# A change to a kernel

A Trainium2 kernel in raw Bass. Each change is traced through the code before it is run; then its result is given, and at the end why.

## The inputs

The reference program's inputs, by name, type and shape:

~~~text
x: float32 [8, 256, 512]
ctx_2048: float32 [8, 256, 512]
L0_xattn_Wq: float32 [512, 512]
L0_xattn_Wk: float32 [128, 512]
L0_xattn_Wv: float32 [128, 512]
L0_xattn_Wfc: float32 [512, 512]
L0_xattn_bfc: float32 [512]
L0_ffn_gate_w: float32 [32, 512]
L0_ffn_Wg: float32 [32, 512, 192]
L0_ffn_Wu: float32 [32, 512, 192]
L0_ffn_Wd: float32 [32, 192, 512]
L0_ffn_cWg: float32 [16, 512, 128]
L0_ffn_cWu: float32 [16, 512, 128]
L0_ffn_cWd: float32 [16, 128, 512]
~~~

## The kernel

This version passes the check below. Parts that the changes do not touch are left out, as marked.

~~~python
from contextlib import ExitStack
import concourse.bass as bass
from concourse import mybir
ALU = mybir.AluOpType
ACT = mybir.ActivationFunctionType
AX = mybir.AxisListType
F32 = mybir.dt.float32
I32 = mybir.dt.int32
U32 = mybir.dt.uint32
BF16 = mybir.dt.bfloat16
F16 = mybir.dt.float16
P = 128
D = 512
C = D // P
NB, S = 8, 256
TT = S // P
NT = NB * TT
H, G, DH = 32, 8, 16
J = H // 2
EPS = 1e-5
DMA = 16
ROWS_QK = 6 * DH
ROWS_ST = ROWS_QK + 2
PLACES = 6
# ... lines 25 to 35 left out
def attention(nc, x_in, ctx_in, wq, wk, wv, wfc, bfc, xs, ident, new, out, xd, kept, xd_stored, gw, gate_w,
              gw_loaded):
    with ExitStack() as ctx:
        sb = lambda n, s, d: ctx.enter_context(nc.sbuf_tensor(n, s, d))
        ps = lambda n, s: ctx.enter_context(nc.psum_tensor(n, s, F32))
        sem = lambda n: ctx.enter_context(nc.semaphore(n))
        Wq, Wfc = sb("Wq", [P, C, D], F32), sb("Wfc", [P, C, D], F32)
        Wk, Wv = sb("Wk", [P, C, P], F32), sb("Wv", [P, C, P], F32)
        Bfc = sb("Bfc", [P, D], F32)
# ... lines 45 to 50 left out
        xn = sb("xn", [P, TT, D], F32)
# ... lines 52 to 64 left out
        o = [sb(f"o{i}", [P, TT, D], F32) for i in range(2)]
        oT = [sb(f"oT{i}", [P, C, P], F32) for i in range(2)]
        s1 = [ps(f"s1{i}", [P, TT, S]) for i in range(2)]
        stp = [ps(f"stp{i}", [P, TT, S]) for i in range(STP)]
        ov = ps("ov", [P, 2, S])
        side, turn = ps("side", [P, 512]), ps("turn", [P, 512])
        turn_cols = turn[:, :].rearrange("p (c t) -> p c t", c=C)
# ... lines 72 to 76 left out
        w_loaded, passed = sem("a_loaded"), sem("passed")
        wk_loaded, wv_loaded, wq_loaded = sem("wk_loaded"), sem("wv_loaded"), sem("wq_loaded")
        GROUPS = tuple(zip(X_BEGINS, X_BEGINS[1:] + (NT,)))
        x_loaded = [sem(f"x_loaded{n}") for n in range(len(GROUPS))]
# ... lines 81 to 85 left out
        xt_full, qp_full, k_full, v_full, mt_full = (sem(n) for n in ("xt_full", "qp_full", "k_full", "v_full", "mt_full"))
        ot_full, fc_full, ovt_full = sem("ot_full"), sem("fc_full"), sem("ovt_full")
        xt_empty, qp_empty, k_empty, v_empty = sem("xt_empty"), sem("qp_empty"), sem("k_empty"), sem("v_empty")
# ... lines 89 to 121 left out
        def _(sp):
            def load_x(k):
                t0, t1 = GROUPS[k]
                sp.dma_start(xs[:, t0:t1, :], xv[:, t0:t1, :]).then_inc(x_loaded[k], DMA)
# ... lines 126 to 135 left out
            def stack_k0():
                for n, ready in ((0, k_hi), (1, k_mid), (2, k_lo)):
                    sp.wait_ge(ready, 1)
                    for at in ROWS_OF_K[n]:
                        dst = kst[0][at:ROWS_QK:PLACES, :, :].rearrange("p g t -> p (g t)")
                        sp.dma_start(dst, k3[0][:, n, :]).then_inc(k_stacked, DMA)
            def stack_q0(c):
                for n, ready in ((0, q0_hi), (1, q0_mid), (2, q0_lo)):
                    sp.wait_ge(ready, c + 1)
                    for at in ROWS_OF_Q[n]:
                        dst = qst[0][at:ROWS_QK:PLACES, c::C, :]
                        sp.dma_start(dst, q0_parts(c)[n]).then_inc(q0_stacked[c], DMA)
            def stack_q(b, n):
# ... lines 149 to 151 left out
                for at in ROWS_OF_Q[n]:
                    dst = qst[b % 2][at:ROWS_QK:PLACES, :, :].rearrange("p h t -> p (h t)")
                    sp.dma_start(dst, q3[b % 2][:, n, :]).then_inc(q_stacked, DMA)
            def stack_k(b, n):
                sp.wait_ge((k_hi, k_mid, k_lo)[n], b + 1)
                for at in ROWS_OF_K[n]:
                    dst = kst[b % 2][at:ROWS_QK:PLACES, :, :].rearrange("p g t -> p (g t)")
                    sp.dma_start(dst, k3[b % 2][:, n, :]).then_inc(k_stacked, DMA)
# ... lines 160 to 163 left out
            def stack_max(n):
                b, c = n // NC, n % NC
                sp.wait_ge(mt_empty, n + 1)
                for l in range(2):
                    for t in range(TT):
                        dst = qst[b % 2][ROWS_QK + l:ROWS_QK + l + 1, c::C, t * P:(t + 1) * P]
                        sp.dma_start(dst, nm[n % 2][t * G:(t + 1) * G, l, :]).then_inc(m_ready[n % 2], DMA)
# ... lines 171 to 173 left out
            def store_normal(tile):
                sp.wait_ge(new_normal, tile + 1)
                sp.dma_start(xd[tile * P:(tile + 1) * P, 0:D], xs[:, tile, :]).then_inc(xd_stored, DMA)
# ... lines 177 to 214 left out
        def _(pool):
            pool.memset(ident[:, :], 0.0).then_inc(ident_ready, 1)
            pool.wait_ge(ident_ready, 1)
            pool.affine_select(out=ident[:, :], in_=ident[:, :], compare_op=ALU.not_equal, fill=1.0, base=0,
# ... lines 219 to 256 left out
        def _(act):
            def deviations(b):
# ... lines 259 to 262 left out
                act.activation(root[:, ts], lnv[:, ts], ACT.Exp, scale=-0.5).then_inc(root_ready, 1)
            def new_deviations(b):
# ... lines 265 to 268 left out
                act.activation(root_new[:, ts], ln_new[:, ts], ACT.Exp, scale=-0.5).then_inc(new_root, 1)
            def x0_evac(t):
                act.wait_ge(xt_full, t + 1)
                act.copy(xnT[:, :, t * P:(t + 1) * P], x0_ps[t].rearrange("p (c t) -> p c t", c=C)).then_inc(xt_empty, 1)
            def x_evac(b, t):
                act.wait_ge(xt_full, b * TT + t + 1)
                act.copy(xnT[:, :, t * P:(t + 1) * P], turn_cols).then_inc(xt_empty, 1)
            def k_first(b):
# ... lines 277 to 279 left out
                act.copy(k3[b % 2][:, 0, :], turn[:, 0:S]).then_inc(k_hi, 1)
            def v_evac(b):
# ... lines 282 to 284 left out
                act.copy(vx[b % 2][:, :, :, 0:DH], side[:, 0:S].rearrange("p (t g d) -> p t g d", t=TT, g=G))\
                   .then_inc(v_empty, 1)
            def q0_first(c):
                act.wait_ge(q0_full, c + 1)
                act.copy(q0_parts(c)[0], q0_ps[c]).then_inc(q0_hi, 1)
            def q_first(b, n):
# ... lines 291 to 296 left out
                act.copy(q_parts(b, n)[0], side[:, :]).then_inc(q_hi, 1)
            def ov_evac(b, p):
# ... lines 299 to 302 left out
                act.copy(xo[pair % 2][:, :, :], ov[:, :, :]).then_inc(ov_empty, 1)
            def o_evac(b, t):
# ... lines 305 to 307 left out
                act.copy(oT[t][:, :, :], turn_cols).then_inc(ot_empty, 1)
            def exponentials(b, j):
# ... lines 310 to 312 left out
                for r in range(2):
                    n = b * H + 2 * j + r
                    act.wait_ge(st_ready, n + 1)
                    act.activation(pt[g % 2][:, 2 * (j % 2) + r, :, :], stp[n % STP][:, :, :], ACT.Exp,
                                   scale=DH ** -0.5).then_inc(exp_done, 1)
# ... lines 318 to 327 left out
            x_evac(1, 0)
            x_evac(1, 1)
            deviations(2)
            q_first(1, 0)
            for b in range(NB):
                for j in range(J):
# ... lines 334 to 336 left out
                    if j == 0 and b < NB - 2:
                        x_evac(b + 2, 0)
# ... lines 339 to 342 left out
                    if j == 2 and b < NB - 2:
                        x_evac(b + 2, 1)
# ... lines 345 to 362 left out
        def _(dve):
# ... lines 364 to 367 left out
            def moments(b):
                if b * TT in X_BEGINS:
                    dve.wait_ge(x_loaded[X_BEGINS.index(b * TT)], DMA)
# ... lines 371 to 376 left out
            def refine(b):
                ts = slice(b * TT, b * TT + TT)
                dve.wait_ge(root_ready, b + 1)
                dve.scalar_tensor_tensor(fix[:, 0, ts], mv[:, ts, 1], EPS, root[:, ts], ALU.add,
                                         ALU.mult).then_inc(fixed, 1)
                dve.wait_ge(fixed, 2 * b + 1)
                dve.scalar_tensor_tensor(fix[:, 1, ts], fix[:, 0, ts], -0.5, root[:, ts], ALU.mult,
                                         ALU.mult).then_inc(fixed, 1)
                dve.wait_ge(fixed, 2 * b + 2)
                dve.scalar_tensor_tensor(rstd[:, ts], fix[:, 1, ts], 1.5, root[:, ts], ALU.add,
                                         ALU.mult).then_inc(rstd_ready, 1)
                dve.wait_ge(rstd_ready, b + 1)
            def normalise(b, t):
                tile = b * TT + t
                if tile >= 2:
                    dve.wait_ge(xt_full, tile - 1)
                dve.tensor_scalar(xn[:, t, :], xs[:, tile, :], mv[:, tile, 0:1], rstd[:, tile:tile + 1],
                                  ALU.subtract, ALU.mult).then_inc(xn_ready, 1)
            def k_split(b):
# ... lines 396 to 398 left out
                dve.tensor_tensor(kres[:, :], turn[:, 0:S], k3[b % 2][:, 0, :], ALU.subtract).then_inc(k_empty, 1)
# ... lines 400 to 422 left out
            def split_max(n):
# ... lines 424 to 426 left out
                dve.tensor_scalar(nm[n % 2][:, 0, :], turn[0:4 * CH, 0:P], -1.0, None, ALU.mult).then_inc(mt_step, 1)
                dve.wait_ge(mt_step, n + 1)
                dve.scalar_tensor_tensor(nm[n % 2][:, 1, :], turn[0:4 * CH, 0:P], -1.0, nm[n % 2][:, 0, :],
                                         ALU.mult, ALU.subtract).then_inc(mt_empty, 1)
            def weigh(b, p):
# ... lines 432 to 435 left out
                v = turn[:, :].rearrange("p (k e) -> p k e", e=VW)
                dve.reciprocal(rec[pair % 2][:, :, :], v[:, :, DH:DH + 1]).then_inc(rec_done, 1)
                dve.wait_ge(rec_done, pair + 1)
                dst = o[b % 2][:, :, :].rearrange("p t (g c d) -> p t g c d", c=C, d=DH)[:, :, :, p, :]
                dve.tensor_tensor(dst, v[:, :, 0:DH].rearrange("p (t k) d -> p t k d", t=TT),
                                  rec[pair % 2][:, :, :].rearrange("p (t k) d -> p t k d", t=TT)
                                  .broadcast_to([P, TT, 2 * C, DH]), ALU.mult).then_inc(ovt_empty, 1)
# ... lines 443 to 454 left out
            def new_refine(b):
                ts = slice(new_tiles(b)[0], new_tiles(b)[-1] + 1)
                dve.wait_ge(new_root, b)
                dve.scalar_tensor_tensor(fix_new[:, 0, ts], mv_new[:, ts, 1], EPS, root_new[:, ts], ALU.add,
                                         ALU.mult).then_inc(new_fixed, 1)
                dve.wait_ge(new_fixed, 2 * b - 1)
                dve.scalar_tensor_tensor(fix_new[:, 1, ts], fix_new[:, 0, ts], -0.5, root_new[:, ts], ALU.mult,
                                         ALU.mult).then_inc(new_fixed, 1)
                dve.wait_ge(new_fixed, 2 * b)
                dve.scalar_tensor_tensor(rstd_new[:, ts], fix_new[:, 1, ts], 1.5, root_new[:, ts], ALU.add,
                                         ALU.mult).then_inc(new_rstd, 1)
                dve.wait_ge(new_rstd, b)
            def new_normalise(tile):
                dve.wait_ge(kept[tile % 2], (tile // 2 + 1) * DMA)
                dve.tensor_scalar(xs[:, tile, :], xs[:, tile, :], mv_new[:, tile, 0:1], rstd_new[:, tile:tile + 1],
                                  ALU.subtract, ALU.mult).then_inc(new_normal, 1)
# ... lines 471 to 539 left out
        def _(pe):
            def transpose_x0(t):
                pe.wait_ge(xn_ready, t + 1)
                for c in range(C):
                    m = pe.transpose(x0_ps[t][:, c * P:(c + 1) * P], xn[:, t, c * P:(c + 1) * P], ident[:, :])
                m.then_inc(xt_full, 1)
            def transpose_x(b, t):
                pe.wait_ge(xn_ready, b * TT + t + 1)
                for c in range(C):
                    m = pe.transpose(turn[:, c * P:(c + 1) * P], xn[:, t, c * P:(c + 1) * P], ident[:, :])
                m.then_inc(xt_full, 1)
# ... lines 551 to 554 left out
            def project_q(b, n, parts):
                if 0 in parts:
                    pe.wait_ge(xt_empty, b * TT + TT)
# ... lines 558 to 563 left out
            def project_k(b):
                pe.wait_ge(c_loaded[b % 2], (b // 2 + 1) * DMA)
                for c in range(C):
                    m = pe.matmul(turn[:, 0:S], Wk[:, c, :], ctxT[b % 2][:, c, :], start=(c == 0), stop=(c == C - 1))
# ... lines 568 to 615 left out
            def transpose_max(n):
                pe.wait_ge(max_done, (n + 1) * 2 * CH)
                pe.transpose(turn[:, 0:P], mx[n % 2][:, :], ident[:, :]).then_inc(mt_full, 1)
            def transpose_values(b, p):
                pair = b * C + p
                pe.wait_ge(ov_empty, pair + 1)
                for t in range(TT):
                    for i in range(2):
                        m = pe.transpose(turn[:, (2 * t + i) * P:(2 * t + i + 1) * P],
                                         xo[pair % 2][:, i, t * P:(t + 1) * P], ident[:, :])
                m.then_inc(ovt_full, 1)
            def transpose_o(b, t):
                for c in range(C):
                    m = pe.transpose(turn[:, c * P:(c + 1) * P], o[b % 2][:, t, c * P:(c + 1) * P], ident[:, :])
# ... lines 630 to 639 left out
            def side_items(b, j):
# ... lines 641 to 649 left out
                if j == 1:
# ... lines 651 to 657 left out
                    if b:
                        if b < NB - 2:
                            pe.wait_ge(xt_empty, (b + 2) * TT + 1)
# ... lines 661 to 663 left out
                if j == 2:
                    if b < NB - 2:
                        if b:
                            pe.wait_ge(mt_empty, b * NC + 2)
                        else:
                            pe.wait_ge(xt_empty, 2 * TT + 1)
# ... lines 670 to 672 left out
                    if b == 0:
                        pe.wait_ge(xt_empty, 3 * TT)
                        transpose_max(chunk_at(0, j))
                if j == 3:
                    if b:
                        if b < NB - 2:
                            pe.wait_ge(xt_empty, (b + 2) * TT + TT)
# ... lines 680 to 759 left out
            for _ in range(20):
                pe.transpose(turn[:, 0:P], ident[:, :], ident[:, :])
# ... lines 762 to 766 left out
            pe.wait_ge(xt_empty, TT)
# ... lines 768 to 773 left out
            for j in range(CH):
                scores_for_max(0, j)
                if j == 0:
                    pe.wait_ge(k_empty, 1)
                    project_k(1)
                if j == 1:
                    pe.wait_ge(k_empty, 2)
                    transpose_x(1, 0)
                if j == 2:
                    pe.wait_ge(xt_empty, TT + 1)
                    transpose_x(1, 1)
            pe.wait_ge(v_empty, 1)
            project_q(1, 0, range(C // 2))
            pe.wait_ge(xt_empty, 2 * TT)
            transpose_max(0)
            project_q(1, 0, range(C // 2, 2 * C))
            for j in range(CH, ENTRY):
                scores_for_max(0, j)
            pe.wait_ge(kst_ready, 1)
            for b in range(NB):
                for j in range(J):
                    scores(b, j)
                    side_items(b, j)
                    if j not in VALUES_FIRST:
                        for b1, j1 in maxima_of(b, j):
                            scores_for_max(b1, j1)
                    if j == 0 and b:
                        values(b - 1, G - 1)
                    elif j and j % 2 == 0:
                        values(b, j // 2 - 1)
                    late_items(b, j)
                    if j in VALUES_FIRST:
                        for b1, j1 in maxima_of(b, j):
                            scores_for_max(b1, j1)
                    last_items(b, j)
            values(NB - 1, G - 1)
            pe.wait_ge(ovt_empty, NB * C - 1)
            transpose_values(NB - 1, 3)
            pe.wait_ge(ovt_empty, NB * C)
            transpose_o(NB - 1, 0)
            pe.wait_ge(fc_empty, (NB - 1) * TT)
            project_out(NB - 1, 0, range(C))
            pe.wait_ge(ot_empty, NB * TT - 1)
            transpose_o(NB - 1, 1)
            pe.wait_ge(fc_empty, NB * TT - 1)
            project_out(NB - 1, 1, range(C))
E_, K_ = 32, 4
TILE = P
NS = (NT * P * K_) // TILE + E_
IL, IS = 192, 128
# ... lines 824 to 829 stand in the diff
LATE = 2 * NB - 5
GT = 4
NG = NT // GT
XW = D + E_
def load_expert(sp, wts, W, loaded, i, p):
    e = i * NW + p
    sp.dma_start(W[:, p, :], wts[bass.ds(e, 1)].rearrange("e p n -> (e p) n")).then_inc(loaded[p], DMA)
def route(nc, gw, gw_loaded, xs, ident, new, xd, out, tabs, wts, W, w_loaded, kept, xd_stored):
    tok, dst, slot_e, slot_buf, cum_i, turns = tabs
    with ExitStack() as ctx:
        sb = lambda n, s, d: ctx.enter_context(nc.sbuf_tensor(n, s, d))
        ps = lambda n, s: ctx.enter_context(nc.psum_tensor(n, s, F32))
        sem = lambda n: ctx.enter_context(nc.semaphore(n))
        st, mv, rstd = new
        eps = sb("r_eps", [P, 1], F32)
        ln, root, fix = sb("r_ln", [P, NT], F32), sb("r_root", [P, NT], F32), sb("r_fix", [P, 2, NT], F32)
        xl = sb("xl", [P, NT - LATE, D], F32)
        xnT = [sb(f"r_xnT{i}", [P, C, GT * P], F32) for i in range(2)]
        parts = [sb(f"parts{i}", [P, GT * P], F32) for i in range(2)]
        ident4 = sb("ident4", [P, E_], F32)
        lg = sb("lg", [P, NT, E_], F32)
        top, idx = sb("top", [P, NT, 8], F32), sb("idx", [P, NT, 8], U32)
        d4, e4 = sb("d4", [P, NT, K_], F32), sb("e4", [P, NT, K_], F32)
        s4, r4 = sb("s4", [P, NT, 1], F32), sb("r4", [P, NT, 1], F32)
        idf = sb("idf", [P, NT, K_], F32)
        w4 = sb("w4", [P, NT, K_], F32)
        wx = sb("wx", [P, GT, K_, E_], F32)
        wa, wb = sb("wa", [P, GT, E_], F32), sb("wb", [P, GT, E_], F32)
        wrow = sb("wrow", [P, NT, E_], F32)
        zeros = sb("r_zeros", [P, D], F32)
        iota_e = sb("iota_e", [P, E_], F32)
        iota_s = sb("iota_s", [P, NS], F32)
        iota_r = sb("iota_r", [P, P], F16)
        iota_q = sb("iota_q", [P, NS], F16)
        none = sb("none", [P, 1], F32)
        number, minus = sb("number", [P, NT], F32), sb("minus", [P, NT], F32)
        away = [sb(f"away{i}", [P, K_, P], F16) for i in range(2)]
        oh = sb("oh", [P, NT, K_, E_], F32)
        pr = sb("pr", [P, NT, K_, E_], F32)
        m1, m2 = sb("m1", [P, GT, E_], F32), sb("m2", [P, GT, E_], F32)
        mask = sb("mask", [P, NT, E_], BF16)
        upper = sb("upper", [P, P], BF16)
        ones = sb("ones", [P, P], BF16)
        up, n_tiles = sb("up", [P, E_], I32), sb("n_tiles", [P, E_], I32)
        sl, cum, base, zero = (sb(n, [P, E_], F32) for n in ("sl", "cum", "base", "zero"))
        placef = sb("placef", [P, NT, K_], F32)
        place, ri, ji = (sb(n, [P, NT, K_], I32) for n in ("place", "ri", "ji"))
        rf, jf, bf, qf = (sb(n, [P, NT, K_], F32) for n in ("rf", "jf", "bf", "qf"))
        end_x, end = sb("end_x", [E_, E_], F32), sb("end", [E_, 1], F32)
        past = sb("past", [E_, NS], BF16)
        sef = sb("sef", [P, NS], F32)
        rown = sb("rown", [P, NT, K_, P], F16)
        ohq = sb("ohq", [P, NT, K_, NS], F16)
        more = sb("more", [P, 1], I32)
        tabf, empty, far = sb("tabf", [P, NS], F32), sb("empty", [P, NS], F32), sb("far", [P, NS], F32)
        xt_ps = [ps(f"r_xt{i}", [P, 512]) for i in range(2)]
        part_ps = [ps(f"part_ps{i}", [P, GT * P]) for i in range(2)]
        lg_ps = ps("r_lg", [P, NT, E_])
        pos_ps, cnt_ps, tab_ps = ps("pos_ps", [P, 512]), ps("cnt_ps", [P, 512]), ps("tab_ps", [P, 512])
# ... lines 889 to 896 left out
        xt_full, xt_empty = sem("r_xtf"), sem("r_xte")
# ... lines 898 to 906 left out
        def _(sp):
            load_expert(sp, wts, W, w_loaded, 0, 0)
            for t in range(LATE, NT):
                sp.wait_ge(late_ready, t - LATE + 1)
                sp.dma_start(xd[t * P:(t + 1) * P, 0:D], xl[:, t - LATE, :]).then_inc(xd_stored, DMA)
# ... lines 912 to 921 left out
        def _(pool):
# ... lines 923 to 932 left out
            pool.iota(iota_s[:, :], [[1, NS]], 0, 0, allow_small_or_imprecise_dtypes=True)
            pool.iota(iota_q[:, :], [[1, NS]], 0, 0, allow_small_or_imprecise_dtypes=True)
            pool.iota(none[:, :], [[0, 1]], NT * P + 1, 1, allow_small_or_imprecise_dtypes=True).then_inc(iotas, 1)
            for g in range(NG):
                pool.wait_ge(w4_ready, g + 1)
                pool.tensor_tensor(wx[:, :, :, :].rearrange("p t k e -> p (t k) e"),
                                   oh[:, of(g), :, :].rearrange("p t k e -> p (t k) e"),
                                   w4[:, of(g), :].rearrange("p t k -> p (t k)").unsqueeze(2)
                                   .broadcast_to([P, GT * K_, E_]), ALU.mult).then_inc(w_step, 1)
# ... lines 942 to 948 left out
        def _(act):
            def x_evac(t):
                act.wait_ge(xt_full, t + 1)
                if t // GT >= 2:
                    act.wait_ge(part_full, t // GT - 1)
                act.copy(xnT[t // GT % 2][:, :, t % GT * P:(t % GT + 1) * P],
                         xt_ps[t % 2][:, :].rearrange("p (c t) -> p c t", c=C)).then_inc(xt_empty, 1)
            def parts_evac(g):
# ... lines 957 to 959 left out
                act.copy(parts[g % 2][:, :], part_ps[g % 2][:, :]).then_inc(part_ready, 1)
            def lg_evac(g):
                act.wait_ge(lg_full, g + 1)
                act.copy(lg[:, of(g), :], lg_ps[:, of(g), :]).then_inc(lg_ready, 1)
# ... lines 964 to 966 left out
            def rows(g):
                act.wait_ge(rf_ready, g + 1)
                for t in range(g * GT, (g + 1) * GT):
# ... lines 970 to 973 left out
                    act.activation(rown[:, t, :, :], away[t % 2][:, :, :], ACT.Relu, bias=number[:, t:t + 1],
                                   scale=minus[:, t:t + 1]).then_inc(rown_ready, 1)
            act.preload_act_table_set("natural_log_exp_and_others")
            x_evac(0)
            x_evac(1)
# ... lines 979 to 981 left out
            act.activation(root[:, LATE:NT], ln[:, LATE:NT], ACT.Exp, scale=-0.5).then_inc(root_ready, 1)
            for t in range(2, GT + 2):
                x_evac(t)
            for g in range(NG - 1):
                parts_evac(g)
                x_evac((g + 1) * GT + 2)
                lg_evac(g)
                x_evac((g + 1) * GT + 3)
                if g < NG - 2:
                    x_evac((g + 2) * GT)
                    x_evac((g + 2) * GT + 1)
# ... lines 993 to 1003 left out
            act.dma_start(xd[:, D:D + E_].rearrange("(t p) e -> p t e", p=P), wrow[:, :, :]).then_inc(w_stored, DMA)
            rows(NG - 1)
        @block.tensor
        def _(pe):
            def transpose(t):
                if t >= LATE:
                    pe.wait_ge(late_ready, t - LATE + 1)
                if t >= 2:
                    pe.wait_ge(xt_empty, t - 1)
                x = xs[:, t, :] if t < LATE else xl[:, t - LATE, :]
                for c in range(C):
                    m = pe.transpose(xt_ps[t % 2][:, c * P:(c + 1) * P], x[:, c * P:(c + 1) * P], ident[:, :])
                m.then_inc(xt_full, 1)
            def partial_logits(g):
                pe.wait_ge(xt_empty, (g + 1) * GT)
# ... lines 1019 to 1063 left out
            pe.matmul(cnt_ps[:, E_:E_ + NS], ones[0:E_, :], past[:, :], start=True, stop=True).then_inc(ends_full, 1)
            for t in range(NT):
                pe.wait_ge(rown_ready, t + 1)
                pe.wait_ge(ohq_ready, t + 1)
                for k in range(K_):
                    m = pe.matmul(tab_ps[:, 0:NS], rown[:, t, k, :], ohq[:, t, k, :], start=(t == 0 and k == 0),
                                  stop=(t == NT - 1 and k == K_ - 1))
            m.then_inc(tab_full, 1)
        @block.vector
        def _(dve):
            made = [0]
            def done(ins):
                made[0] += 1
                ins.then_inc(step, 1)
                dve.wait_ge(step, made[0])
            def largest(g):
                ts = range(g * GT, (g + 1) * GT)
                dve.wait_ge(lg_ready, g + 1)
                for t in ts:
                    s = dve.max(top[:, t, :], lg[:, t, :])
                done(s)
                for t in ts:
                    s = dve.max_index(idx[:, t, :], top[:, t, :], lg[:, t, :])
                done(s)
                dve.tensor_tensor(d4[:, of(g), :], top[:, of(g), 0:K_], top[:, of(g), 0:1].broadcast_to([P, GT, K_]),
                                  ALU.subtract).then_inc(d4_ready, 1)
                done(dve.tensor_copy(idf[:, of(g), :], idx[:, of(g), 0:K_]))
                done(dve.tensor_tensor(oh[:, of(g), :, :].rearrange("p t k e -> p (t k) e"),
                                       iota_e[:, :].unsqueeze(1).broadcast_to([P, GT * K_, E_]),
                                       idf[:, of(g), :].rearrange("p t k -> p (t k)").unsqueeze(2)
                                       .broadcast_to([P, GT * K_, E_]), ALU.is_equal))
                dve.tensor_tensor(m1[:, :, :], oh[:, of(g), 0, :], oh[:, of(g), 1, :], ALU.add)
                done(dve.tensor_tensor(m2[:, :, :], oh[:, of(g), 2, :], oh[:, of(g), 3, :], ALU.add))
                dve.tensor_tensor(mask[:, of(g), :], m1[:, :, :], m2[:, :, :], ALU.add).then_inc(mask_ready, 1)
            def weights(g):
                dve.wait_ge(e4_ready, g + 1)
                done(dve.tensor_reduce(s4[:, of(g), :], e4[:, of(g), :], AX.X, ALU.add))
                done(dve.reciprocal(r4[:, of(g), :], s4[:, of(g), :]))
                dve.tensor_tensor(w4[:, of(g), :], e4[:, of(g), :], r4[:, of(g), :].broadcast_to([P, GT, K_]),
                                  ALU.mult).then_inc(w4_ready, 1)
            def rows(g):
                dve.wait_ge(pos_full, g + 1)
                done(dve.tensor_tensor(pr[:, of(g), :, :], oh[:, of(g), :, :],
                                       pos_of(g).unsqueeze(2).broadcast_to([P, GT, K_, E_]), ALU.mult))
                done(dve.tensor_reduce(placef[:, of(g), :], pr[:, of(g), :, :], AX.X, ALU.add))
                done(dve.tensor_copy(place[:, of(g), :], placef[:, of(g), :]))
                done(dve.tensor_scalar(ri[:, of(g), :], place[:, of(g), :], P - 1, None, ALU.bitwise_and))
                dve.tensor_scalar(rf[:, of(g), :], ri[:, of(g), :], -1.0, None, ALU.mult).then_inc(rf_ready, 1)
            dve.memset(eps[:, :], EPS)
            for t in range(LATE, NT):
                s = dve.bn_aggr(mv[:, t, :], st[:, t, :])
# ... lines 1115 to 1123 stand in the diff
            done(dve.scalar_tensor_tensor(fix[:, 1, late], fix[:, 0, late], -0.5, root[:, late], ALU.mult, ALU.mult))
            done(dve.scalar_tensor_tensor(rstd[:, late], fix[:, 1, late], 1.5, root[:, late], ALU.add, ALU.mult))
            for t in range(LATE, NT):
                dve.tensor_scalar(xl[:, t - LATE, :], xs[:, t, :], mv[:, t, 0:1], rstd[:, t:t + 1], ALU.subtract,
                                  ALU.mult).then_inc(late_ready, 1)
            dve.wait_ge(iotas, 2)
            dve.tensor_scalar(minus[:, :], number[:, :], -1.0, None, ALU.mult).then_inc(minus_ready, 1)
            largest(0)
            for g in range(1, NG):
                largest(g)
                weights(g - 1)
                if g < NG - 1:
                    rows(g - 1)
            dve.wait_ge(cnt_full, 1)
            done(dve.tensor_scalar(up[:, :], cnt_ps[:, 0:E_], float(TILE - 1), None, ALU.add))
            done(dve.tensor_scalar(n_tiles[:, :], up[:, :], TILE.bit_length() - 1, None, ALU.arith_shift_right))
            done(dve.tensor_scalar(sl[:, :], n_tiles[:, :], 1.0, None, ALU.max))
            done(dve.tensor_tensor_scan(cum[:, :], sl[:, :], zero[:, :], 0.0, ALU.add, ALU.add))
            dve.tensor_tensor(base[:, :], cum[:, :], sl[:, :], ALU.subtract)
            done(dve.tensor_tensor(end_x[:, :], cum[0:E_, :], ident[0:E_, 0:E_], ALU.mult))
            done(dve.tensor_reduce(end[:, :], end_x[:, :], AX.X, ALU.add))
            dve.tensor_scalar(past[:, :], iota_s[0:E_, :], end[:, :], None, ALU.is_ge).then_inc(ends_ready, 1)
            weights(NG - 1)
            rows(NG - 2)
            rows(NG - 1)
            for k in range(K_):
                s = dve.tensor_tensor(pr[:, :, k, :], oh[:, :, k, :], base[:, :].unsqueeze(1).broadcast_to([P, NT, E_]),
                                      ALU.mult)
            dve.tensor_scalar(ji[:, :, :], place[:, :, :], 7, None, ALU.arith_shift_right)
            done(s)
            done(dve.tensor_reduce(bf[:, :, :], pr[:, :, :, :], AX.X, ALU.add))
            done(dve.tensor_copy(jf[:, :, :], ji[:, :, :]))
            done(dve.tensor_tensor(qf[:, :, :], bf[:, :, :], jf[:, :, :], ALU.add))
            for t in range(NT):
                dve.tensor_tensor(ohq[:, t, :, :], iota_q[:, :].unsqueeze(1).broadcast_to([P, K_, NS]),
                                  qf[:, t, :].unsqueeze(2).broadcast_to([P, K_, NS]), ALU.is_equal).then_inc(ohq_ready, 1)
            done(dve.tensor_copy(cum_i[:, :], cum[:, :]))
            done(dve.tensor_scalar(more[:, :], cum_i[:, E_ - 1:E_], 1, None, ALU.add))
            done(dve.tensor_scalar(turns[:, 0:1], more[:, :], 1, None, ALU.arith_shift_right))
            dve.tensor_scalar(turns[:, 1:2], turns[:, 0:1], 2, 2, ALU.mult, ALU.subtract)
            dve.wait_ge(ends_full, 1)
            done(dve.tensor_scalar(sef[:, :], cnt_ps[:, E_:E_ + NS], float(E_ - 1), None, ALU.min))
            done(dve.tensor_copy(slot_e[:, 0:NS], sef[:, :]))
            dve.tensor_scalar(slot_buf[:, 0:NS], slot_e[:, 0:NS], NW - 1, None, ALU.bitwise_and)
            dve.wait_ge(tab_full, 1)
            done(dve.tensor_copy(tabf[:, :], tab_ps[:, 0:NS]))
            done(dve.tensor_scalar(empty[:, :], tabf[:, :], 0.0, none[:, :], ALU.is_equal, ALU.mult))
            dve.tensor_scalar(tok[:, 0:NS], tabf[:, :], 1.0, 1.0, ALU.max, ALU.subtract)
            done(dve.tensor_tensor(far[:, :], tabf[:, :], empty[:, :], ALU.add))
            done(dve.tensor_scalar(dst[:, :], far[:, :], 1.0, None, ALU.subtract))
def experts(nc, ident, xd, out, tabs, wts, W, w_loaded):
    tok, dst, slot_e, slot_buf, cum_i, turns = tabs
    with ExitStack() as ctx:
        sb = lambda n, s, d: ctx.enter_context(nc.sbuf_tensor(n, s, d))
        ps = lambda n, s: ctx.enter_context(nc.psum_tensor(n, s, F32))
        sem = lambda n: ctx.enter_context(nc.semaphore(n))
# ... lines 1180 to 1203 stand in the diff
                sp.wait_ge(w_loaded[p], i * DMA + DMA)
                sp.sem_inc(experts_ready, 1)
            for p in range(NW - 1):
                arrived(0, p)
            with sp.Fori(1, E_ // NW) as i:
                for p in range(NW):
                    last = sp.value_load(cum_i[0:1, bass.ds(i * NW + p - NW, 1)], min_val=1, max_val=NS)
                    sp.wait_ge(slots_done, last)
                    load_expert(sp, wts, W, w_loaded, i, p)
                    arrived(i if p else i - 1, (p - 1) % NW)
            arrived(E_ // NW - 1, NW - 1)
        def count(eng):
            return (eng.value_load(turns[0:1, 0:1], min_val=E_ // 2, max_val=NS // 2),
                    eng.value_load(turns[0:1, 1:2], min_val=E_ - 2, max_val=NS - 2))
        @block.gpsimd
# ... lines 1219 to 1226 stand in the diff
                pool.indirect_dma_start(xg[p][:, :], None, xd[:, :], bass.IndirectOffsetOnAxis(idx[p][:, :], 0))\
                    .then_inc(x_loaded[p], DMA)
            def add(s, p):
                pool.tensor_copy(yidx[p][:, :], dst[:, bass.ds(s, 1)]).then_inc(yi_ready, 1)
                pool.wait_ge(yi_ready, s + 1)
                pool.sem_inc(passed, 1)
                pool.wait_ge(y_empty, s + 1)
                pool.sem_inc(passed, 1)
                if not (isinstance(s, int) and s == 0):
                    pool.wait_ge(y_added, s * DMA)
                    pool.sem_inc(passed, 1)
                pool.indirect_dma_start(out[:, :], bass.IndirectOffsetOnAxis(yidx[p][:, :], 0), yb[p][:, :], None,
# ... lines 1239 to 1275 stand in the diff
            with act.Fori(1, NS // 2) as i:
                with act.If(i < n):
# ... lines 1278 to 1283 stand in the diff
                dve.wait_ge(at_full, s + 1)
                dve.tensor_copy(aT[p][:, :, :], at_ps[:, 0:3, :]).then_inc(at_empty, 1)
            def weights_of(s, p):
# ... lines 1287 to 1324 stand in the diff
                m.then_inc(gu_full, 1)
            def transpose_a(s, p):
                pe.wait_ge(a_ready, s + 1)
                for c in range(3):
                    m = pe.transpose(at_ps[:, c, :], a[p][:, c * P:(c + 1) * P], ident[:, :])
                m.then_inc(at_full, 1)
            def down(s, p, buf):
                pe.wait_ge(at_empty, s + 1)
                if not (isinstance(s, int) and s == 0):
                    pe.wait_ge(y_empty, s)
                for c in range(3):
                    m = pe.matmul(y_ps[:, :], aT[p][:, c, :],
                                  W[:, bass.ds(buf, 1), GW + c * D:GW + (c + 1) * D].rearrange("p a d -> p (a d)"),
                                  start=(c == 0), stop=(c == 2))
                m.then_inc(slots_done, 1)
            def slot(s, p, first=False):
                e = pe.value_load(slot_e[0:1, bass.ds(s, 1)], min_val=0, max_val=E_ - 1)
                buf = pe.value_load(slot_buf[0:1, bass.ds(s, 1)], min_val=0, max_val=NW - 1)
                if not first:
# ... lines 1344 to 1353 stand in the diff
            with pe.Fori(1, NS // 2) as i:
                with pe.If(i < n):
                    slot(i * 2, 0)
                    slot(i * 2 + 1, 1)
            transpose_a(last + 1, 1)
            down(last + 1, 1, pe.value_load(slot_buf[0:1, bass.ds(last + 1, 1)], min_val=0, max_val=NW - 1))
def build(nc, t, out):
    xd = nc.dram_tensor("xd", (NT * P, XW), F32, kind="Internal").ap()
    with ExitStack() as ctx:
        sb = lambda n, s, d: ctx.enter_context(nc.sbuf_tensor(n, s, d))
        xs, ident = sb("xs", [P, NT, D], F32), sb("ident", [P, P], F32)
        new = (sb("st_new", [P, NT, 6], F32), sb("mv_new", [P, NT, 2], F32), sb("rstd_new", [P, NT], F32))
# ... lines 1366 to 1373 stand in the diff
        W = sb("W", [P, NW, WW], F32)
        route(nc, gw, gw_loaded, xs, ident, new, xd, out, tabs, t["wts"], W, w_loaded, kept, xd_stored)
        experts(nc, ident, xd, out, tabs, t["wts"], W, w_loaded)
def kernel(**inputs):
    import numpy as np
    import concourse.bacc as bacc
    from concourse.bass_utils import run_bass_kernel_spmd
    a = {k: np.asarray(v) for k, v in inputs.items()}
    order = np.arange(D).reshape(G, C, DH).transpose(1, 2, 0).reshape(-1)
    order_k = np.arange(P).reshape(G, DH).T.reshape(-1)
    def rows_in(w):
        return w.reshape(C, P, -1).transpose(1, 0, 2)
# ... lines 1386 to 1392 stand in the diff
        "x": a["x"].reshape(NT * P, D),
        "ctx": a["ctx_2048"].transpose(0, 2, 1).reshape(NB, C, P, S).transpose(0, 2, 1, 3),
        "wq": rows_in(a["L0_xattn_Wq"].T[:, order]),
        "wk": rows_in(a["L0_xattn_Wk"].T[:, order_k]),
        "wv": rows_in(a["L0_xattn_Wv"].T),
        "wfc": rows_in(a["L0_xattn_Wfc"].T),
        "bfc": np.broadcast_to(a["L0_xattn_bfc"], (P, D)),
        "gate_w": rows_in(a["L0_ffn_gate_w"].T),
        "wts": expert_rows(),
    }
    arrays = {f"in_{k}": np.ascontiguousarray(v) for k, v in arrays.items()}
    nc = bacc.Bacc("TRN2", target_bir_lowering=False, num_devices=1)
    t = {k[3:]: nc.dram_tensor(k, v.shape, F32, kind="ExternalInput").ap() for k, v in arrays.items()}
    out = nc.dram_tensor("out_x", ((NT + 1) * P, D), F32, kind="ExternalOutput").ap()
    build(nc, t, out)
    r = run_bass_kernel_spmd(nc, [arrays], core_ids=[0])
    return r.results[0]["out_x"][:NT * P].reshape(NB, S, D)
~~~

## The check

Each version is built for the chip and then run in the instruction-level simulator with its race detector on. The run must end, and the outputs must be finite and agree with the reference within bounds. A version can fail by a data race, a semaphore race, a deadlock, NaN or inf, wrong values, a read of memory that it has not written, or a refusal by the build. The simulator fills memory that was never written with NaN and refuses most reads of bytes that still belong to an earlier tile.

## Change 1, to the kernel above

~~~diff
--- before.py
+++ after.py
@@ -824,6 +824,8 @@
 IW = IL + IS
 IP = 3 * P
 SMALL = 0.05
+Q = 32
+QB = P // Q
 NW = 4
 GW = C * 2 * IW
 WW = GW + 3 * D
@@ -1115,9 +1117,9 @@
             s.then_inc(var_ready, 1)
             dve.tensor_reduce(ident4[:, :], ident[:, :].rearrange("p (c e) -> p e c", e=E_), AX.X,
                               ALU.add).then_inc(id4_ready, 1)
-            dve.memset(tok[:, NS:NS + 2], 0)
-            dve.memset(slot_e[:, NS:NS + 2], 0)
-            dve.memset(slot_buf[:, NS:NS + 2], 0)
+            dve.memset(tok[:, NS:NS + 4], 0)
+            dve.memset(slot_e[:, NS:NS + 4], 0)
+            dve.memset(slot_buf[:, NS:NS + 4], 0)
             dve.wait_ge(root_ready, 1)
             late = slice(LATE, NT)
             done(dve.scalar_tensor_tensor(fix[:, 0, late], mv[:, late, 1], EPS, root[:, late], ALU.add, ALU.mult))
@@ -1180,24 +1182,27 @@
         idx = [sb(f"gidx{i}", [P, 1], U32) for i in range(2)]
         yidx = [sb(f"yidx{i}", [P, 1], U32) for i in range(2)]
         xg = [sb(f"xg{i}", [P, XW], F32) for i in range(2)]
-        wt = [sb(f"wt{i}", [P, 1], F32) for i in range(2)]
-        xT = [sb(f"xT{i}", [P, C, P], F32) for i in range(2)]
+        wt = [sb(f"wt{i}", [P, 2], F32) for i in range(2)]
+        xb = [sb(f"xb{i}", [P, D], F32) for i in range(2)]
+        xT = [sb(f"xT{i}", [P, C // 2, P, 2], F32) for i in range(2)]
         sg = [sb(f"sg{i}", [P, IW], F32) for i in range(2)]
         a = [sb(f"a{i}", [P, IP], F32) for i in range(2)]
         aT = [sb(f"aT{i}", [P, 3, P], F32) for i in range(2)]
         yb = [sb(f"yb{i}", [P, D], F32) for i in range(2)]
-        xt_ps = [ps(f"xt_ps{i}", [P, 512]) for i in range(2)]
         g_ps = [ps(f"g_ps{i}", [P, 512]) for i in range(2)]
         u_ps = [ps(f"u_ps{i}", [P, 512]) for i in range(2)]
         at_ps, y_ps = ps("at_ps", [P, 4, P]), ps("y_ps", [P, D])
         experts_ready, slots_done = sem("experts_ready"), sem("slots_done")
         idx_ready, x_loaded = sem("idx_ready"), [sem(f"xg_loaded{i}") for i in range(2)]
-        xt_full, xt_empty, gu_full = sem("xt_full2"), sem("xt_empty2"), sem("gu_full")
+        turned, gu_full = sem("turned"), sem("gu_full")
+        x_ready = [sem(f"x_ready{i}") for i in range(2)]
         wt_ready = sem("wt_ready")
         sg_ready, a_ready, at_full, at_empty = sem("sg_ready"), sem("a_ready"), sem("at_full"), sem("at_empty")
         y_empty, y_added, yi_ready = sem("y_empty"), sem("y_added"), sem("yi_ready")
         passed = sem("e_passed")
         block = ctx.enter_context(nc.Block())
+        def moved(s, p):
+            return (s - p) * (QB * DMA // 2) + QB * DMA
         @block.sync
         def _(sp):
             def arrived(i, p):
@@ -1219,8 +1224,7 @@
         def _(pool):
             def gather(s, p):
                 if not (isinstance(s, int) and s < 2):
-                    pool.wait_ge(xt_full, s - 1)
-                    pool.wait_ge(wt_ready, s - 1)
+                    pool.wait_ge(turned, s - 1)
                 pool.tensor_copy(idx[p][:, :], tok[:, bass.ds(s, 1)]).then_inc(idx_ready, 1)
                 pool.wait_ge(idx_ready, s + 1)
                 pool.sem_inc(passed, 1)
@@ -1239,37 +1243,43 @@
                                         compute_op=ALU.add).then_inc(y_added, DMA)
             for s in range(4):
                 gather(s, s % 2)
+            gather(4, 0)
             add(0, 0)
+            gather(5, 1)
             n, last = count(pool)
             with pool.Fori(1, NS // 2) as i:
                 with pool.If(i < n):
                     for p in range(2):
-                        gather(i * 2 + p + 2, p)
                         add(i * 2 + p - 1, 1 - p)
+                        gather(i * 2 + p + 4, p)
             add(last + 1, 1)
             pool.wait_ge(y_added, last * DMA + 2 * DMA)
             for p in range(2):
-                pool.wait_ge(x_loaded[p], n * DMA + DMA)
+                pool.wait_ge(x_loaded[p], n * DMA + 2 * DMA)
         @block.scalar
         def _(act):
-            def x_evac(s, p):
-                act.wait_ge(xt_full, s + 1)
-                act.copy(xT[p][:, :, :], xt_ps[p][:, :].rearrange("p (c t) -> p c t", c=C)).then_inc(xt_empty, 1)
+            def x_move(s, p):
+                act.wait_ge(turned, s + 1)
+                if not (isinstance(s, int) and s < 2):
+                    act.wait_ge(gu_full, s - 1)
+                for i in range(QB):
+                    act.dma_start(xT[p][:, :, i * Q:(i + 1) * Q, :].rearrange("m h r l -> m h (r l)"),
+                                  xb[p][i * Q:(i + 1) * Q, :]).then_inc(x_ready[p], DMA)
             def silu(s, p):
                 act.wait_ge(gu_full, s + 1)
                 act.activation(sg[p][:, :], g_ps[p][:, 0:IW], ACT.Silu).then_inc(sg_ready, 1)
             def y_evac(s, p):
                 act.wait_ge(slots_done, s + 1)
-                act.wait_ge(wt_ready, s + 1)
                 if not (isinstance(s, int) and s < 2):
                     act.wait_ge(y_added, (s - 1) * DMA)
-                act.activation(yb[p][:, :], y_ps[:, :], ACT.Copy, scale=wt[p][:, :]).then_inc(y_empty, 1)
+                act.copy(yb[p][:, :], y_ps[:, :]).then_inc(y_empty, 1)
             def slot(s, p, first=False):
                 silu(s, p)
-                x_evac(s + 1, 1 - p)
                 if not first:
                     y_evac(s - 1, 1 - p)
-            x_evac(0, 0)
+                x_move(s + 2, p)
+            x_move(0, 0)
+            x_move(1, 1)
             slot(0, 0, first=True)
             slot(1, 1)
             n, last = count(act)
@@ -1278,6 +1288,9 @@
                     slot(i * 2, 0)
                     slot(i * 2 + 1, 1)
             y_evac(last + 1, 1)
+            for p in range(2):
+                act.wait_ge(x_ready[p], n * (QB * DMA) + QB * DMA)
+                act.sem_inc(passed, 1)
         @block.vector
         def _(dve):
             def at_evac(s, p):
@@ -1287,38 +1300,45 @@
                 e = dve.value_load(slot_e[0:1, bass.ds(s, 1)], min_val=0, max_val=E_ - 1)
                 dve.wait_ge(x_loaded[p], (s - p) * (DMA // 2) + DMA)
                 if not (isinstance(s, int) and s < 2):
-                    dve.wait_ge(y_empty, s - 1)
-                dve.tensor_copy(wt[p][:, :], xg[p][:, bass.ds(e + D, 1)]).then_inc(wt_ready, 1)
+                    dve.wait_ge(a_ready, s - 1)
+                dve.tensor_copy(wt[p][:, 0:1], xg[p][:, bass.ds(e + D, 1)]).then_inc(wt_ready, 1)
+                dve.wait_ge(wt_ready, s + 1)
+                return dve.tensor_scalar(wt[p][:, 1:2], wt[p][:, 0:1], SMALL, None, ALU.mult)
+            def turn(s, p):
+                weights_of(s, p)
+                if not (isinstance(s, int) and s < 2):
+                    dve.wait_ge(x_ready[p], moved(s - 2, p))
+                dve.transpose(xb[p][:, :].rearrange("p (h r l) -> p h l r", r=Q, l=2), xg[p][:, 0:D]).then_inc(turned, 1)
             def gated(s, p):
-                weights_of(s, p)
                 dve.wait_ge(sg_ready, s + 1)
-                dve.tensor_tensor(a[p][:, 0:IL], u_ps[p][:, 0:IL], sg[p][:, 0:IL], ALU.mult)
-                dve.scalar_tensor_tensor(a[p][:, IL:IW], u_ps[p][:, IL:IW], SMALL, sg[p][:, IL:IW], ALU.mult,
+                dve.scalar_tensor_tensor(a[p][:, 0:IL], u_ps[p][:, 0:IL], wt[p][:, 0:1], sg[p][:, 0:IL], ALU.mult,
+                                         ALU.mult)
+                dve.scalar_tensor_tensor(a[p][:, IL:IW], u_ps[p][:, IL:IW], wt[p][:, 1:2], sg[p][:, IL:IW], ALU.mult,
                                          ALU.mult).then_inc(a_ready, 1)
             for p in range(2):
                 dve.memset(a[p][:, IW:IP], 0.0)
+            turn(0, 0)
+            turn(1, 1)
             gated(0, 0)
+            turn(2, 0)
             at_evac(0, 0)
             gated(1, 1)
+            turn(3, 1)
             n, last = count(dve)
             with dve.Fori(1, NS // 2) as i:
                 with dve.If(i < n):
                     for p in range(2):
                         at_evac(i * 2 + p - 1, 1 - p)
                         gated(i * 2 + p, p)
+                        turn(i * 2 + p + 2, p)
             at_evac(last + 1, 1)
         @block.tensor
         def _(pe):
-            def transpose_x(s, p):
-                pe.wait_ge(x_loaded[p], (s - p) * (DMA // 2) + DMA)
-                for c in range(C):
-                    m = pe.transpose(xt_ps[p][:, c * P:(c + 1) * P], xg[p][:, c * P:(c + 1) * P], ident[:, :])
-                m.then_inc(xt_full, 1)
             def gate_up(s, p, buf):
-                pe.wait_ge(xt_empty, s + 1)
+                pe.wait_ge(x_ready[p], moved(s, p))
                 for ps_, g in ((g_ps, 0), (u_ps, 1)):
                     for c in range(C):
-                        m = pe.matmul(ps_[p][:, 0:IW], xT[p][:, c, :],
+                        m = pe.matmul(ps_[p][:, 0:IW], xT[p][:, c // 2, :, c % 2],
                                       W[:, bass.ds(buf, 1), (2 * c + g) * IW:(2 * c + g + 1) * IW]
                                       .rearrange("p a f -> p (a f)"),
                                       start=(c == 0), stop=(c == C - 1))
@@ -1344,10 +1364,8 @@
                     transpose_a(s - 1, 1 - p)
                 pe.wait_ge(experts_ready, e + 1)
                 gate_up(s, p, buf)
-                transpose_x(s + 1, 1 - p)
                 if not first:
                     down(s - 1, 1 - p, pe.value_load(slot_buf[0:1, bass.ds(s - 1, 1)], min_val=0, max_val=NW - 1))
-            transpose_x(0, 0)
             slot(0, 0, first=True)
             slot(1, 1)
             n, last = count(pe)
@@ -1366,8 +1384,8 @@
         kept = [ctx.enter_context(nc.semaphore(f"kept{i}")) for i in range(2)]
         xd_stored = ctx.enter_context(nc.semaphore("xd_stored"))
         gw, gw_loaded = sb("gw", [P, C, E_], F32), ctx.enter_context(nc.semaphore("gw_loaded"))
-        tabs = (sb("tok", [P, NS + 2], U32), sb("dst", [P, NS], U32), sb("slot_e", [P, NS + 2], I32),
-                sb("slot_buf", [P, NS + 2], I32), sb("cum_i", [P, E_], I32), sb("turns", [P, 2], I32))
+        tabs = (sb("tok", [P, NS + 4], U32), sb("dst", [P, NS], U32), sb("slot_e", [P, NS + 4], I32),
+                sb("slot_buf", [P, NS + 4], I32), sb("cum_i", [P, E_], I32), sb("turns", [P, 2], I32))
         w_loaded = [ctx.enter_context(nc.semaphore(f"w_loaded{i}")) for i in range(NW)]
         attention(nc, t["x"], t["ctx"], t["wq"], t["wk"], t["wv"], t["wfc"], t["bfc"], xs, ident, new, out, xd, kept,
                   xd_stored, gw, t["gate_w"], gw_loaded)
@@ -1386,7 +1404,8 @@
     def expert_rows():
         both = lambda n: np.concatenate([a[f"L0_ffn_W{n}"], np.repeat(a[f"L0_ffn_cW{n}"], 2, axis=0)],
                                         axis=1 if n == "d" else 2)
-        gu = np.stack([both("g"), both("u")], 2).reshape(E_, C, P, 2, IW).transpose(0, 2, 1, 3, 4).reshape(E_, P, GW)
+        gu = np.stack([both("g"), both("u")], 2).reshape(E_, QB, C, Q, 2, IW).transpose(0, 3, 1, 2, 4, 5)
+        gu = gu.reshape(E_, P, GW)
         d = np.concatenate([both("d"), np.zeros((E_, IP - IW, D), np.float32)], axis=1)
         return np.concatenate([gu, d.reshape(E_, 3, P, D).transpose(0, 2, 1, 3).reshape(E_, P, 3 * D)], axis=2)
     arrays = {
~~~

### Trace

1. The diff, hunk by hunk.
- Constants: `Q = 32`, `QB = 4`.
- `route`: the tail memsets of `tok`, `slot_e`, `slot_buf` grow to `NS:NS + 4`.
- `experts` allocations: `wt` becomes [128, 2]; new `xb` [128, 512]; `xT` becomes [128, 2, 128, 2]; `xt_ps` goes; `xt_full`, `xt_empty` give way to `turned`, `x_ready[2]`; `moved(s, p) = (s - p)*32 + 64`.
- Pool `gather`: waits `turned >= s - 1` in place of two waits.
- Pool order: prologue gains `gather(4, 0)`, `gather(5, 1)`; loop gathers `i*2 + p + 4`; final wait `n*DMA + 2*DMA`. ACT: `x_move` (four DMAs `xb` to `xT`) replaces `x_evac`; `y_evac` becomes a plain copy.
- ACT tail: waits on `x_ready[p]`.
- DVE: `weights_of` waits `a_ready`, writes two columns of `wt`; new `turn` with `dve.transpose`; `gated` scales by `wt`. PE: `transpose_x` goes; `gate_up` waits `x_ready`.
- PE slot: transposes removed.
- `build`: tables widen to `NS + 4`.
- Host: `gu` rows reordered.

2. Counts. NS = 16*128*4/128 + 32 = 96; `turns` gives n and last = 2n - 2, slots 0..2n-1, with 16 <= n <= 48. The context `for s in range(4): gather(s, s % 2)` is unchanged. Before the change, pool gathers were 0..3 plus `i*2 + p + 2` for i = 1..n-1, which repeats neither: i = 1 gives 4 and 5. Last is 2n+1, so each parity would get n+1 gathers, matching the old final wait `n*DMA + DMA`. But the old DVE `wt_ready` ends at 2n and gather 2n+1 needs `wt_ready >= 2n`: met. The old count agrees.
After the change: gathers 0..5, then i = 1 gives 6, 7, and i = n-1 gives 2n+2, 2n+3. Each parity has n+2 gathers, so `x_loaded[p]` ends at 16n + 32, matching the new final wait. The highest index is 2n+3 <= 99 = NS + 3, inside `tok` and covered by the wider memset.

3. Does `turned` reach what the last gather needs? Turns: 0..3, then `i*2 + p + 2`, up to 2n+1; `turned` ends at 2n+2. Gather 2n+3 waits `turned >= 2n+2`: met exactly. `slot_e` is read up to 2n+1 <= 97, in bounds. `xg[p]` is read by the `wt` copy and the transpose of turn s-2; the copy is completed by `dve.wait_ge(wt_ready, s + 1)` and the transpose increments `turned`. The overwrite is ordered.

4. `x_ready` counts. Moves 0, 1, then `x_move(s + 2, p)` for slots 0..2n-1: moves 0..2n+1, n+1 per parity, 64 each, ending at 64n + 64 as the tail waits. `moved(0,0) = 64`, `moved(2,0) = 128`, `moved(3,1) = 128`. Can move s+2 fill the count for move s? It is issued after `gu_full >= s+1`, which follows PE's wait on `moved(s, p)`. Only one group of four is in flight per semaphore and the wait takes all four. The same wait guards the overwrite of `xT[p]`; the overwrite of `xb[p]` is guarded by `dve.wait_ge(x_ready[p], moved(s - 2, p))`.

5. A cycle? Pool prologue: gather 2 needs turn 0, gather 3 turn 1, gather 4 `turned >= 3` (turn 2). Turn 2 follows `gated(0, 0)`, which needs silu 0, gate_up 0, move 0, turn 0: free. `gather(5, 1)` needs turn 3 after `add(0, 0)`, which waits `y_empty >= 1`. `y_evac(0)` sits in ACT slot 1 after `x_move(2, 0)` (turn 2 done) and silu 1; `down(0)` needs `at_evac(0, 0)`, after turn 2. Turn 3 needs only gather 3 and `gated(1, 1)`. Loop i = 1: `add(1)` needs `y_evac(1)` in ACT slot 2, after `x_move(3)` and silu 2; `down(1)` needs `at_evac(1)`, after turn 3. `gather(6, 0)` needs turn 4, which needs gather 4 and `gated(2)`. `y_evac(2)` waits `y_added >= 16` from `add(0)`. No cycle forms in these chains.

6. The new instruction in `weights_of`: `return dve.tensor_scalar(wt[p][:, 1:2], wt[p][:, 0:1], SMALL, None, ALU.mult)`. Its read of column 0 is closed by the `wt_ready` wait. Its write of column 1 carries no increment: `turn` calls `weights_of(s, p)` and drops the returned instruction. Who reads column 1? `gated`'s second `scalar_tensor_tensor`, with `wt[p][:, 1:2]` as pointer scalar. Order on DVE for slot 0: tensor_scalar, transpose 0, turn 1, then `dve.wait_ge(sg_ready, 1)`. That wait comes through silu 0, gate_up 0, move 0 and `turned >= 1`, an increment on the transpose that follows the write on the same engine. In addition, `dve.wait_ge(wt_ready, 2)` in turn 1 waits on a later DVE copy. The Trainium skill, "VectorE: DVE Perf Modes", states that one intervening DVE op or a semaphore removes the stale same-engine read; here both stand between. For a middle slot, turn s precedes `gated(s-1)` and turn s+1 precedes `gated(s)`. The last `gated(2n-1)` follows turn 2n. The overwrite of `wt[p]` in turn s waits `a_ready >= s-1`, the increment on `gated(s-2)`'s second op; its first op precedes it in the queue. This closes.

7. Other removed waits. `y_evac` no longer reads `wt`, so `wt_ready` and `y_empty` waits go safely. `g_ps[p]`, `u_ps[p]`: gate_up s follows `transpose_a(s - 1)`, which waits `a_ready >= s`. `sg[p]`: silu s follows gu_full s+1, hence `gated(s-1)`. Weighting `a` instead of `y` is linear, so the sum is unchanged.

8. Layout. The same page says the DVE transpose works in 32x32 blocks. Input token t = 32i + r, feature d = 32b + q, b = 0..15. The stream at partition 32i + q, position 32b + r, holds x[t, d]. The output view `p h l r` has h = 8, l = 2, so b = 2h + l, stored at h*64 + 2r + l. The output is [128, 8, 2, 32] against a [128, 512] input: equal counts, unequal rank. Whether the builder accepts that, the Trainium skill does not say.

9. The move. Destination view is [128, 2, 64]; source is [32, 512]. Both hold 16384 elements, with 256-byte runs. In flat order the source is (q, h8, 64) and the destination (m, h, 64), so 2m + h = 8q + h8: q = m // 4, h8 = 2(m % 4) + h. Chunk c = 2h + l at partition m therefore holds b = 4(m % 4) + c, d = 128(m % 4) + 32c + m // 4. Host: `reshape(E_, QB, C, Q, 2, IW)` splits d = 128j + 32c + q, and the transpose puts (q, j) first, m = 4q + j, then c. Both sides agree. The token column is 32i + r, so token order is kept. Partitions come from dim 0 on both sides, both are fp32 in SBUF, and four moves cover all of `xT[p]`. The stationary operand `xT[p][:, c // 2, :, c % 2]` is [128, 128] at step 2 inside a row.

10. Space. SBUF grows by 2 x 2 KiB for `xb` plus a few bytes; PSUM drops from eight banks to six. The total of `attention` cannot be formed from the printed lines.

11. Weighing. Counts, indices, layout and waits close. Remaining risks lie in the build: the 4-D output of `dve.transpose` and the DMA from [32, 512] to [128, 2, 64], which the printed lines do not settle. The riskiest access is the unsignalled write of `wt[p][:, 1:2]`, closed by `.then_inc(turned, 1)` on the following transpose and `dve.wait_ge(sg_ready, s + 1)`. The forecast is a pass.

Verdict before the run: it passes the check (chance of passing: 62 in 100).

### Result

The version passed the check. It also gave the right result on a Trainium2 chip.

## Why change 1 passed

A near version failed with a data race:

~~~text
RaceCondition: Single-core race (core 0)
WRITE(wt0) without proper synchronization with prior op READ(wt0) which is DVE instruction #743, but this WRITE is only synchronized with DVE instructions through #742.
Prior Instruction I-7039 : DVE TensorScalarPtr wait:S[sg_ready]>=1 out=[dt.float32@a0_set:[[384, 128], [1, 192]]] in=[dt.float32@u_ps0_set:[[512, 128], [1, 192]], dt.float32@wt0_set:[[2, 128], [1, 1]], dt.float32@sg0_set:[[320, 128], [1, 192]]] op0=AluOpType.mult reverse0=False op1=AluOpType.mult reverse1=False apply_transpose=False is_tensor_scalar_addr=False is_scalar_tensor_tensor=True is_tensor_tensor_scan=False negate_second_output=False 
[cut]
~~~

From that version to this one:

~~~diff
--- before.py
+++ after.py
@@ -1291,4 +1291,5 @@
             for p in range(2):
                 act.wait_ge(x_ready[p], n * (QB * DMA) + QB * DMA)
+                act.sem_inc(passed, 1)
         @block.vector
         def _(dve):
@@ -1299,4 +1300,6 @@
                 e = dve.value_load(slot_e[0:1, bass.ds(s, 1)], min_val=0, max_val=E_ - 1)
                 dve.wait_ge(x_loaded[p], (s - p) * (DMA // 2) + DMA)
+                if not (isinstance(s, int) and s < 2):
+                    dve.wait_ge(a_ready, s - 1)
                 dve.tensor_copy(wt[p][:, 0:1], xg[p][:, bass.ds(e + D, 1)]).then_inc(wt_ready, 1)
                 dve.wait_ge(wt_ready, s + 1)
~~~

The exposed place is the reuse of `wt[p]`. The change moves its readers from `y_evac` to the two `scalar_tensor_tensor` ops of `gated`, while `turn` rewrites it two slots ahead. On DVE `turn(2, 0)` directly follows `gated(0, 0)`, so `dve.tensor_copy(wt[p][:, 0:1], ...)` comes right behind ops that take `wt0` as pointer scalar. The only other wait, on `x_loaded[p]`, orders the gather and says nothing of those reads.

`dve.wait_ge(a_ready, s - 1)` closes it. `a_ready` rises once per slot, on the second op of `gated`: s = 2 waits for 1, from `gated(0, 0)`; s = 3 waits for 2, from `gated(1, 1)`; the last turn, s = 2n+1, waits for 2n, from `gated` of slot 2n-1.

The near version lacks that wait; its only other difference, the missing `act.sem_inc(passed, 1)` at the tail of ACT, does not touch `wt`. Its message names the read, I-7039, with `wt0_set` among the inputs and 192 columns of `a0_set` as output: the `0:IL` op of `gated` (IL = 192), waiting `sg_ready` >= 1, so slot 0. The write is cut from the message; the code gives it as the copy in `turn(2, 0)`, the first write to `wt0` after that op, into the column 0 that the op reads.

The deciding rule comes from the message: on DVE a write needs synchronisation with an earlier read by a compute instruction of the same engine; queue order does not count. The Trainium skill, "VectorE: DVE Perf Modes", measures only same-engine read-after-write. The near version on a chip: not run.

The trace in hindsight. The forecast was right. Step 6 decided it, closing the overwrite of `wt[p]` with the `a_ready >= s-1` wait, although step 11 ranked the unsignalled write of column 1 as riskier. Steps 2, 5 and 7 rest on printed lines: the two writes to `turns` with `count`, `transpose_a(s - 1, 1 - p)` ahead of `gate_up`, and the loop bodies. The result settles the doubts of steps 8, 10 and 11: the build accepts the 4-D output of `dve.transpose` and the DMA from [32, 512] to [128, 2, 64], and the buffers fit. The right result on the chip agrees with the layout of step 9.

To carry over. When a change moves the reader of a double-buffered tile onto the engine that also rewrites it, check that a wait that covers the last reader of the earlier slot, or an explicit drain, comes before the rewrite; on DVE the race detector does not take queue order as ordering.
